# A change to a kernel

A Trainium2 kernel in Tile for eight cores. Each change is traced through the code before it is run; then its result is given, and at the end why.

## The inputs

From the reference program:

~~~python
kernel_name = 'mk_adj_resnorm_d4_adj_r2_9a5f46'
~~~

The reference program's inputs, by name, type and shape, before any split over the cores:

~~~text
x: bfloat16 [32, 256, 256]
adj: bfloat16 [32, 256, 256]
L0_gnn_W: bfloat16 [256, 256]
L0_gnn_b: bfloat16 [256]
L1_gnn_kernel: bfloat16 [256, 256]
L2_gnn_kernel: bfloat16 [256, 256]
L2_gnn_bias: bfloat16 [256]
L3_gnn_Wv: bfloat16 [256, 256]
L3_gnn_bv: bfloat16 [256]
L3_gnn_aw: bfloat16 [512, 1]
L3_gnn_ab: bfloat16 [1]
L3_gnn_Wk: bfloat16 [3, 256, 256]
L3_gnn_bk: bfloat16 [3, 256]
~~~

## The kernel

This version passes the check below. Lines that stand in the diff are not repeated here, as marked.

~~~python
import concourse.bass as bass
import concourse.tile as tile
from concourse import mybir
from concourse.masks import make_identity
ACT = mybir.ActivationFunctionType
OP = mybir.AluOpType
BF = mybir.dt.bfloat16
F32 = mybir.dt.float32
# ... lines 9 to 15 stand in the diff
class Op:
    __slots__ = ("name", "b", "opts", "reads", "writes", "bufs", "fn", "preds", "succs", "bl", "fin", "eng", "start")
    def __init__(self, name, b, opts, reads, writes, fn, bufs=()):
        self.name, self.b, self.opts, self.fn, self.bufs = name, b, opts, fn, tuple(bufs)
# ... lines 20 to 27 stand in the diff
        self.ops.append(Op(name, b, opts, reads, writes, fn, bufs))
    def order(self, bias):
        made, users = {}, {}
        for o in self.ops:
            for v in o.writes:
                made.setdefault(v, []).append(o)
            for q in o.bufs:
                users.setdefault(q, []).append(o)
        for o in self.ops:
            seen = set()
            for v in o.reads:
                for p in made.get(v, ()):
                    if p is not o and id(p) not in seen:
                        seen.add(id(p))
                        o.preds.append(p)
                        p.succs.append(o)
        done = {}
        def level(o):
            if id(o) not in done:
                done[id(o)] = min(o.opts.values()) + max((level(s) + self.HOP for s in o.succs), default=0.0)
            return done[id(o)]
        for o in self.ops:
            o.bl = level(o) + bias(o)
        free = {}
        bank_free = {i: 0.0 for i in range(NBANK)}
        left = {q: len(u) for q, u in users.items()}
        rel = {}
        todo, out = list(self.ops), []
        while todo:
            best = None
            for o in todo:
                if any(p.fin is None for p in o.preds):
                    continue
                need = [q for q in o.bufs if q not in self.bank]
                tb = 0.0
                if need:
                    fr = sorted(bank_free.values())
                    if len(fr) < len(need):
                        continue
                    tb = fr[len(need) - 1]
                pick = None
                for e, d in o.opts.items():
                    s = max(free.get(e, 0.0), tb)
                    for v in o.reads:
# ... lines 72 to 78 stand in the diff
                if best is None or key < best[0]:
                    best = (key, o, pick)
            _, o, (e, s, d) = best
            todo.remove(o)
            o.eng, o.start, o.fin = e, s, s + d
            free[e] = o.fin
            for q in o.bufs:
                if q not in self.bank:
                    i = min(bank_free, key=bank_free.get)
                    del bank_free[i]
                    self.bank[q] = i
                left[q] -= 1
                rel[q] = max(rel.get(q, 0.0), o.fin)
                if left[q] == 0:
                    bank_free[self.bank[q]] = rel[q] + self.HOP
# ... lines 94 to 99 stand in the diff
    G = Graph()
    with (
        tc.sbuf_pool(name="cst", bufs=1) as cst,
        tc.psum_pool(name="ps", bufs=1) as psp,
    ):
        names = set()
        def sb(name, shape, dt=BF):
            assert name not in names, name
            names.add(name)
            return cst.tile(shape, dt, name=name)
        nc.scalar.preload_act_table_set("natural_log_exp_and_others")
        A = [sb(f"A{b}", [128, 2, 256]) for b in range(NB)]
        x0 = [sb(f"x0_{b}", [128, 2, 256]) for b in range(NB)]
        W0 = sb("W0", [128, 2, 256])
        W1 = sb("W1", [128, 2, 256])
        W2 = sb("W2", [128, 2, 256])
        Wk = sb("Wk", [128, 3, 2, 256])
        Wv = sb("Wv", [128, 2, 256])
        aw = sb("aw", [128, 4])
        bv = sb("bv", [128, 2])
        ab = sb("ab", [128, 1])
        bL0 = sb("bL0", [128, 256])
        bL2 = sb("bL2", [1, 256])
        bk = sb("bk", [1, 3, 256])
        ident = sb("ident", [128, 128])
        make_identity(nc, ident[:])
        ones = sb("ones", [128, 128])
        nc.vector.memset(ones[:], 1.0)
        epsT = sb("epsT", [128, 1], F32)
# ... lines 129 to 134 stand in the diff
            return ins[name][b, :, :].rearrange("(p c) o -> p c o", p=128)
        q = [nc.sync, nc.scalar]
        loads = []
        loads += [("A0", A[0], bsrc("adj", 0)), ("x0_0", x0[0], bsrc("x", 0))]
        loads += [("A1", A[1], bsrc("adj", 1)), ("W0", W0, wsrc("L0_gnn_W"))]
        loads += [("x0_1", x0[1], bsrc("x", 1)), ("A2", A[2], bsrc("adj", 2))]
        loads += [("bL0", bL0, ins["L0_gnn_b"][:].unsqueeze(0).broadcast_to([128, 256]))]
        loads += [("x0_2", x0[2], bsrc("x", 2)), ("A3", A[3], bsrc("adj", 3)), ("x0_3", x0[3], bsrc("x", 3))]
        loads += [("W1", W1, wsrc("L1_gnn_kernel")), ("W2", W2, wsrc("L2_gnn_kernel")), ("Wv", Wv, wsrc("L3_gnn_Wv"))]
        loads += [("bL2", bL2, ins["L2_gnn_bias"][:].unsqueeze(0)), ("bk", bk, ins["L3_gnn_bk"][:, :].unsqueeze(0))]
        loads += [("aw", aw, ins["L3_gnn_aw"][:, :].rearrange("(s p) q -> p (s q)", p=128))]
        loads += [("bv", bv, ins["L3_gnn_bv"][:].rearrange("(s p) -> p s", p=128))]
        loads += [("ab", ab, ins["L3_gnn_ab"][:].unsqueeze(0).broadcast_to([128, 1]))]
        loads += [("Wk", Wk, ins["L3_gnn_Wk"][:, :, :].rearrange("k (c p) o -> p k c o", p=128))]
        for i, (nm, t, src) in enumerate(loads):
# ... lines 150 to 156 stand in the diff
            return P(buf)[:].rearrange("p (c f) -> p c f", c=2)
        def Pb(buf):
            return P(buf)[:].bitcast(BF)[:, 0:512].rearrange("p (c f) -> p c f", c=2)
        def copy(e, dst, src):
            if e == "ACT":
                nc.scalar.copy(dst, src)
            else:
# ... lines 164 to 169 stand in the diff
            return nc.vector if e == "DVE" else nc.gpsimd
        bs0, bsum = T("bs0", (1, 256)), T("bsum", (1, 256))
        WvT, bvb = T("WvT"), T("bvb", (128, 2, 128))
        us, u1p, u2b = T("us", (128, 8), F32), T("u1p", (128, 2, 2)), T("u2b", (128, 2, 128))
# ... lines 174 to 180 stand in the diff
        G.add("bsum", 0, {"Pool": 1200.0}, ["bk"], ["bsum"], f)
        def f(e):
            for fc in range(2):
                for oc in range(2):
                    nc.tensor.transpose(Pb("wvp")[:, oc, fc * 128:(fc + 1) * 128], Wv[:, fc, oc * 128:(oc + 1) * 128], ident[:])
        G.add("wvp", 0, {"PE": 2 * U}, ["Wv"], ["wvp"], f, ["wvp"])
        G.add("WvT", 0, EVW, ["wvp"], ["WvT"], lambda e: copy(e, WvT[:], Pb("wvp")), ["wvp"])
        def f(e):
            for oc in range(2):
# ... lines 190 to 212 stand in the diff
                      [f"{w}.{b}" for w in writes], fn, [f"{q}.{b}" for q in bufs])
            def p3(q):
                return P3(f"{q}.{b}")
            def pb(q):
# ... lines 217 to 227 stand in the diff
                    for mc in range(2):
                        nc.tensor.transpose(pb("atp")[:, mc, ncn * 128:(ncn + 1) * 128], A[b][:, ncn, :].rearrange("p (k c) -> p c k", c=2)[:, mc, :], ident[:])
            add("trA", {"PE": 2 * U}, [f"A{b}"], ["atp"], f, ["atp"])
            add("AT", EVW, ["atp"], ["AT"], lambda e: copy(e, AT[:], pb("atp")), ["atp"])
            def f(e):
                veng(e).tensor_tensor(out=xb[:], in0=x0[b][:], in1=bL0[:].unsqueeze(1).broadcast_to([128, 2, 256]), op=OP.add)
            add("xb", {"DVE": 335.0, "Pool": 1200.0}, [f"x0_{b}", "bL0"], ["xb"], f)
# ... lines 235 to 254 stand in the diff
            add("sp", {"PE": U}, ["sdb"], ["sp"], f, ["sp"])
# ... lines 256 to 346 stand in the diff
            xT, sjc = t("xT"), t("sjc", (128, 2, 2), F32)
            e1, e2, ee, al = t("e1"), t("e2"), t("ee"), t("al")
            Y2, Y1, PT = t("Y2"), t("Y1"), t("PT")
            de, dr, rbc = t("de", (128, 2), F32), t("dr", (128, 2)), t("rbc", (128, 256))
            for n in range(2):
                def f(e, n=n):
                    for fc in range(2):
                        nc.tensor.transpose(pb("xtp")[:, fc, n * 128:(n + 1) * 128], x3[:, n, fc * 128:(fc + 1) * 128], ident[:])
                add(f"xtp{n}", {"PE": U}, [f"x3{n}"], ["xtp"], f, ["xtp"])
            add("xT", EVW, ["xtp"], ["xT"], lambda e: copy(e, xT[:], pb("xtp")), ["xtp"])
# ... lines 357 to 418 stand in the diff
                cc.remote_dma_broadcast_einops(every[:, b, :, :], mine[:, b, :], remote_sem=cc.sems[b], repeat="R p f -> S p R f")
                cc.wait_inc(cc.sems[b], 16, acquire=[every[:, b, :, :]])
            add("send", {"Pool": 100.0}, ["x40", "x41"], ["every"], f)
            add("store", {"SP": 100.0}, ["every"], ["out"],
                lambda e: nc.sync.dma_start(out=out[:, :, :].rearrange("(r b) (p c) f -> b p r (c f)", b=NB, p=128)[b],
                                            in_=every[:, b, :, :]))
        for b in range(NB):
            batch(b)
        order = G.order(lambda o: 4000.0 * (NB - 1 - o.b))
        with tc.collective(replica_groups=[list(range(8))], shared_outs=[every[:]], sems=NB) as cc:
            with tc.manual_schedule(engines={mybir.EngineType.PE, mybir.EngineType.DVE, mybir.EngineType.Activation, mybir.EngineType.Pool, mybir.EngineType.SP}):
                for o in order:
                    o.fn(o.eng)
~~~

## The check

Each version is built for the chip and then run in the instruction-level simulator with its race detector on. The run must end, and the outputs must be finite and agree with the reference within bounds. A version can fail by a data race, a semaphore race, a deadlock, NaN or inf, wrong values, a read of memory that it has not written, or a refusal by the build. The simulator fills memory that was never written with NaN and refuses most reads of bytes that still belong to an earlier tile. Tile gives a tile its slot at its first write; tiles of one tag take their slots in the order in which the code first writes them, while other ready work may be reordered; a deadlock over slots is found when the kernel is built.

## Change 1, to the kernel above

~~~diff
--- before.py
+++ after.py
@@ -9,7 +9,9 @@
 MESH = ("core_a", "core_b", "hbm")
 EPS = 1e-5
 NB = 4
-NBANK = 7
+NBANK = 8
+Y0ACT = (0, 1, 2, 3)
+RACT = ()
 U = 120.0
 def input_shard_spec():
     return {"x": (MESH, None, None), "adj": (MESH, None, None)}
@@ -20,8 +22,8 @@
         self.reads, self.writes = tuple(reads), tuple(writes)
         self.preds, self.succs, self.fin = [], [], None
 class Graph:
-    LAT = {"SP": 0.0}
     HOP = 190.0
+    SAME = {"DVE": 130.0, "ACT": 145.0, "Pool": 110.0, "PE": 0.0, "SP": 0.0}
     def __init__(self):
         self.ops, self.release, self.bank = [], {}, {}
     def add(self, name, b, opts, reads, writes, fn, bufs=()):
@@ -72,7 +74,7 @@
                         if v in self.release:
                             s = max(s, self.release[v])
                     for p in o.preds:
-                        s = max(s, p.fin + (self.HOP if p.eng != e else 0.0))
+                        s = max(s, p.fin + (self.HOP if p.eng != e else self.SAME[e]))
                     if pick is None or s + d < pick[1] + pick[2]:
                         pick = (e, s, d)
                 key = (pick[1], -o.bl)
@@ -94,6 +96,21 @@
             out.append(o)
         out.sort(key=lambda o: o.start)
         return out
+    def warm(self, order, fn, until, gap):
+        res, t = [], 500.0
+        for o in order:
+            if o.eng == "PE":
+                hole = o.start - t
+                lim = gap if o.start > until else 150.0
+                while hole > lim:
+                    n = int(min(512, hole * (1.1 if o.start < until else 1.2)))
+                    w = Op("warm", 0, {"PE": 0.0}, (), (), lambda e, n=n: fn(n))
+                    w.eng = "PE"
+                    res.append(w)
+                    hole -= 430.0 if o.start < until else 10000.0
+                t = o.fin
+            res.append(o)
+        return res
 def kernel(tc, ins, outs):
     nc = tc.nc
     out = outs[0]
@@ -129,6 +146,12 @@
         nc.vector.memset(epsT[:], EPS)
         mine = sb("mine", [128, NB, 512])
         every = sb("every", [128, NB, 8, 512])
+        pw = sb("pw", [128, 4], F32)
+        pw2 = sb("pw2", [128, 4], F32)
+        nc.vector.memset(pw[:], 2.0)
+        nc.gpsimd.tensor_scalar(out=pw2[:, 0:2], in0=pw[:, 0:2], scalar1=EPS, scalar2=-0.5, op0=OP.add, op1=OP.pow)
+        nc.gpsimd.tensor_scalar(out=pw2[:, 2:4], in0=pw[:, 0:2], scalar1=-0.5, scalar2=None, op0=OP.pow)
+        nc.gpsimd.tensor_tensor(out=pw2[:, 0:2], in0=pw[:, 0:2], in1=pw2[:, 2:4], op=OP.mult)
         def wsrc(name):
             return ins[name][:, :].rearrange("(c p) o -> p c o", p=128)
         def bsrc(name, b):
@@ -150,7 +173,6 @@
             q[i % 2 if i < 4 else 0].dma_start(out=t[:], in_=src)
             G.release[nm] = 2150.0 + 400.0 * (i + 1) + (1000 if nm == "Wk" else 0)
         banks = [psp.tile([128, 512], F32, name=f"bank{i}") for i in range(NBANK)]
-        misc = psp.tile([128, 512], F32, name="misc")
         def P(buf):
             return banks[G.bank[buf]]
         def P3(buf):
@@ -164,6 +186,7 @@
                 nc.vector.tensor_copy(dst, src)
         EVH = {"ACT": 264.0, "DVE": 331.0}
         EVW = {"ACT": 478.0, "DVE": 331.0}
+        EVF = {"ACT": 478.0, "DVE": 598.0}
         def T(nm, shape=(128, 2, 256), dt=BF):
             return sb(nm, list(shape), dt)
         def veng(e):
@@ -174,7 +197,6 @@
         c2 = T("c2", (128, 1, 2), F32)
         abf = T("abf", (128, 1), F32)
         awv = aw[:].rearrange("p (s c) -> p c s", c=2)
-        up = misc[:, 64:72]
         def f(e):
             nc.gpsimd.tensor_tensor(out=bs0[:], in0=bk[:, 0, :], in1=bk[:, 1, :], op=OP.add)
             nc.gpsimd.tensor_tensor(out=bsum[:], in0=bs0[:], in1=bk[:, 2, :], op=OP.add)
@@ -190,23 +212,28 @@
                 nc.gpsimd.tensor_scalar(out=bvb[:, oc, :], in0=ones[:], scalar1=bv[:, oc:oc + 1], scalar2=None, op0=OP.mult)
         G.add("bvb", 0, {"Pool": 700.0}, ["bv"], ["bvb"], f)
         def f(e):
+            up = P("up")
             for fc in range(2):
                 for oc in range(2):
                     nc.tensor.matmul(up[:, 2 * fc:2 * fc + 2], lhsT=WvT[:, oc, fc * 128:(fc + 1) * 128], rhs=awv[:, oc, :], start=(oc == 0), stop=(oc == 1))
             for oc in range(2):
                 nc.tensor.matmul(up[:, 4:6], lhsT=bvb[:, oc, :], rhs=awv[:, oc, :], start=(oc == 0), stop=(oc == 1))
-        G.add("up", 0, {"PE": 170.0}, ["WvT", "bvb", "aw"], ["up"], f)
-        def f(e):
-            nc.vector.tensor_copy(us[:, 0:6], up[:, 0:6])
-            u = us[:, 0:4].rearrange("p (c s) -> p c s", s=2)
-            nc.vector.tensor_copy(u1p[:, :, 0], u[:, :, 0])
-            nc.vector.tensor_scalar(out=u1p[:, :, 1], in0=u[:, :, 0], scalar1=0.2, scalar2=None, op0=OP.mult)
+        G.add("up", 0, {"PE": 170.0}, ["WvT", "bvb", "aw"], ["up"], f, ["up"])
+        G.add("us", 0, {"DVE": 72.0}, ["up"], ["us"], lambda e: nc.vector.tensor_copy(us[:, 0:6], P("up")[:, 0:6]), ["up"])
+        usv = us[:, 0:4].rearrange("p (c s) -> p c s", s=2)
+        def f(e):
+            nc.gpsimd.tensor_copy(u1p[:, :, 0], usv[:, :, 0])
+            nc.gpsimd.tensor_scalar(out=u1p[:, :, 1], in0=usv[:, :, 0], scalar1=0.2, scalar2=None, op0=OP.mult)
+        G.add("u1p", 0, {"Pool": 350.0}, ["us"], ["uc"], f)
+        def f(e):
             for fc in range(2):
-                nc.vector.tensor_scalar(out=u2b[:, fc, :], in0=ones[:], scalar1=us[:, 2 * fc + 1:2 * fc + 2], scalar2=None, op0=OP.mult)
-            nc.vector.tensor_copy(abf[:], ab[:])
-            nc.vector.scalar_tensor_tensor(out=c2[:, 0, 0:1], in0=us[:, 4:5], scalar=us[:, 5:6], in1=abf[:], op0=OP.add, op1=OP.add)
-            nc.vector.tensor_scalar(out=c2[:, 0, 1:2], in0=c2[:, 0, 0:1], scalar1=0.2, scalar2=None, op0=OP.mult)
-        G.add("uc", 0, {"DVE": 750.0}, ["up", "ab"], ["uc"], f)
+                nc.gpsimd.tensor_scalar(out=u2b[:, fc, :], in0=ones[:], scalar1=us[:, 2 * fc + 1:2 * fc + 2], scalar2=None, op0=OP.mult)
+        G.add("u2b", 0, {"Pool": 1148.0}, ["us"], ["uc"], f)
+        G.add("abf", 0, {"Pool": 177.0}, ["ab"], ["abf"], lambda e: nc.gpsimd.tensor_copy(abf[:], ab[:]))
+        G.add("c1", 0, {"DVE": 130.0}, ["us", "abf"], ["c1"],
+              lambda e: nc.vector.scalar_tensor_tensor(out=c2[:, 0, 0:1], in0=us[:, 4:5], scalar=us[:, 5:6], in1=abf[:], op0=OP.add, op1=OP.add))
+        G.add("c2", 0, {"Pool": 177.0}, ["c1"], ["uc"],
+              lambda e: nc.gpsimd.tensor_scalar(out=c2[:, 0, 1:2], in0=c2[:, 0, 0:1], scalar1=0.2, scalar2=None, op0=OP.mult))
         def batch(b):
             def add(name, opts, reads, writes, fn, bufs=()):
                 G.add(f"{name}{b}", b, opts, [r if r in G.release or r in ("bsum", "uc") else f"{r}.{b}" for r in reads],
@@ -217,11 +244,9 @@
                 return Pb(f"{q}.{b}")
             def t(nm, shape=(128, 2, 256), dt=BF):
                 return sb(f"{nm}_{b}", list(shape), dt)
-            m0 = 16 * b
-            rp, sjp, dp = misc[:, m0:m0 + 2], misc[:, m0 + 2:m0 + 6].rearrange("p (m s) -> p m s", s=2), misc[:, m0 + 6:m0 + 8]
             xb, AT = t("xb"), t("AT")
             r, deg, epd = t("r", (128, 2), F32), t("deg", (128, 2), F32), t("epd", (128, 2), F32)
-            lg, ds = t("lg", (128, 2), F32), t("ds", (128, 2, 2), F32)
+            lg, ds = t("lg", (128, 2), F32), t("ds", (128, 2), F32)
             sdb, sdr = t("sdb", (128, 2)), t("sdr", (1, 256))
             def f(e):
                 for ncn in range(2):
@@ -235,20 +260,30 @@
             def f(e):
                 for ncn in range(2):
                     for mc in range(2):
-                        nc.tensor.matmul(rp[:, ncn:ncn + 1], lhsT=AT[:, mc, ncn * 128:(ncn + 1) * 128], rhs=ones[:, 0:1], start=(mc == 0), stop=(mc == 1))
-            add("rs", {"PE": 110.0}, ["AT"], ["rp"], f)
-            def f(e):
-                nc.vector.reciprocal(r[:], rp)
-                nc.vector.tensor_scalar(out=deg[:], in0=rp, scalar1=1.0, scalar2=None, op0=OP.add)
-            add("rdeg", {"DVE": 150.0}, ["rp"], ["r", "deg"], f)
+                        nc.tensor.matmul(P(f"rp.{b}")[:, ncn:ncn + 1], lhsT=AT[:, mc, ncn * 128:(ncn + 1) * 128], rhs=ones[:, 0:1], start=(mc == 0), stop=(mc == 1))
+            add("rs", {"PE": 110.0}, ["AT"], ["rp"], f, ["rp"])
+            def f(e):
+                nc.vector.reciprocal(r[:], P(f"rp.{b}")[:, 0:2])
+                nc.vector.tensor_scalar(out=deg[:], in0=P(f"rp.{b}")[:, 0:2], scalar1=1.0, scalar2=None, op0=OP.add)
+            add("rdeg", {"DVE": 150.0}, ["rp"], ["r", "deg"], f, ["rp"])
+            rd, AT2, dI = t("rd", (128, 2), F32), t("AT2"), t("dI", (128, 2, 128))
+            add("rd", {"DVE": 75.0}, ["deg"], ["rd"], lambda e: nc.vector.reciprocal(rd[:], deg[:]))
+            for mc in range(2):
+                def f(e, mc=mc):
+                    if e == "ACT":
+                        nc.scalar.mul(AT2[:, mc, :], AT[:, mc, :], rd[:, mc:mc + 1])
+                    else:
+                        veng(e).tensor_scalar(out=AT2[:, mc, :], in0=AT[:, mc, :], scalar1=rd[:, mc:mc + 1], scalar2=None, op0=OP.mult)
+                add(f"AT2{mc}", {"DVE": 130.0, "Pool": 527.0, "ACT": 358.0}, ["rd", "AT"], ["AT2"], f)
+                add(f"dI{mc}", {"DVE": 100.0, "Pool": 400.0}, ["rd"], ["AT2"],
+                    lambda e, mc=mc: veng(e).tensor_scalar(out=dI[:, mc, :], in0=ident[:], scalar1=rd[:, mc:mc + 1], scalar2=None, op0=OP.mult))
             add("epd", {"Pool": 130.0}, ["deg"], ["epd"],
                 lambda e: nc.gpsimd.tensor_scalar(out=epd[:], in0=deg[:], scalar1=EPS, scalar2=None, op0=OP.mult))
-            def f(e):
-                nc.scalar.activation(lg[:], deg[:], ACT.Ln)
-                nc.scalar.activation(ds[:, 0, :], lg[:], ACT.Exp, scale=-0.5)
-                nc.scalar.activation(ds[:, 1, :], lg[:], ACT.Exp, scale=0.5)
+            add("lg", {"ACT": 95.0}, ["deg"], ["lg"], lambda e: nc.scalar.activation(lg[:], deg[:], ACT.Ln))
+            def f(e):
                 nc.scalar.activation(sdb[:], lg[:], ACT.Exp, scale=0.5)
-            add("ds", {"ACT": 400.0}, ["deg"], ["ds", "sdb"], f)
+                nc.scalar.activation(ds[:], lg[:], ACT.Exp, scale=0.5)
+            add("ds", {"ACT": 190.0}, ["lg"], ["ds", "sdb"], f)
             def f(e):
                 for c in range(2):
                     nc.tensor.matmul(p3("sp")[0:1, 0, c * 128:(c + 1) * 128], lhsT=sdb[:, c:c + 1], rhs=ident[:], start=True, stop=True)
@@ -256,91 +291,97 @@
             add("sdr", EVH, ["sp"], ["sdr"], lambda e: copy(e, sdr[:], p3("sp")[0:1, 0, :]), ["sp"])
             def agg(L, xin, xn, W, Wn, diag=False, bias=None):
                 tT = t(f"tT{L}")
-                for fc in range(2):
-                    def f(e, fc=fc):
+                def f(e):
+                    for fc in range(2):
                         o = p3(f"t{L}")[:, fc, :]
                         for mc in range(2):
-                            nc.tensor.matmul(o, lhsT=xin[:, mc, fc * 128:(fc + 1) * 128], rhs=AT[:, mc, :], start=(mc == 0), stop=(mc == 1 and not diag))
+                            nc.tensor.matmul(o, lhsT=xin[:, mc, fc * 128:(fc + 1) * 128], rhs=(AT2 if diag else AT)[:, mc, :], start=(mc == 0), stop=(mc == 1 and not diag))
                         if diag:
                             for mc in range(2):
-                                nc.tensor.matmul(o[:, mc * 128:(mc + 1) * 128], lhsT=xin[:, mc, fc * 128:(fc + 1) * 128], rhs=ident[:], start=False, stop=(mc == 1))
-                    add(f"t{L}{fc}", {"PE": (3 if diag else 2) * U}, ["AT"] + xn, [f"t{L}{fc}"], f, [f"t{L}"])
-                    add(f"tT{L}{fc}", EVH, [f"t{L}{fc}"], [f"tT{L}{fc}"],
-                        lambda e, fc=fc: copy(e, tT[:, fc, :], p3(f"t{L}")[:, fc, :]), [f"t{L}"])
-                for n in range(2):
-                    def f(e, n=n):
+                                nc.tensor.matmul(o[:, mc * 128:(mc + 1) * 128], lhsT=xin[:, mc, fc * 128:(fc + 1) * 128], rhs=dI[:, mc, :], start=False, stop=(mc == 1))
+                add(f"t{L}", {"PE": (6 if diag else 4) * U}, ["AT2" if diag else "AT"] + xn, [f"t{L}"], f, [f"t{L}"])
+                add(f"tT{L}", EVF, [f"t{L}"], [f"tT{L}"], lambda e: copy(e, tT[:], p3(f"t{L}")), [f"t{L}"])
+                def f(e):
+                    for n in range(2):
                         o = p3(f"z{L}")[:, n, :]
                         for fc in range(2):
                             nc.tensor.matmul(o, lhsT=tT[:, fc, n * 128:(n + 1) * 128], rhs=W[:, fc, :], start=(fc == 0), stop=(fc == 1 and bias is None))
                         if bias is not None:
                             nc.tensor.matmul(o, lhsT=bias[0][0:1, n * 128:(n + 1) * 128], rhs=bias[1][0:1, :], start=False, stop=True)
-                    add(f"z{L}{n}", {"PE": (2 if bias is None else 3) * U}, [f"tT{L}0", f"tT{L}1", Wn] + (["sdr", "bL2"] if bias else []), [f"z{L}{n}"], f, [f"z{L}"])
-            def relu_add(L, zb, res, rn, y, halves):
-                if halves:
-                    for n in range(2):
-                        add(f"y{L}{n}", {"DVE": 335.0}, [f"{zb}{n}", *rn], [f"y{L}{n}"],
-                            lambda e, n=n: nc.vector.scalar_tensor_tensor(out=y[:, n, :], in0=p3(zb)[:, n, :], scalar=0.0, in1=res[:, n, :], op0=OP.max, op1=OP.add), [zb])
+                add(f"z{L}", {"PE": (4 if bias is None else 6) * U}, [f"tT{L}", Wn] + (["sdr", "bL2"] if bias else []), [f"z{L}"], f, [f"z{L}"])
+            def relu_add(L, zb, res, rn, y):
+                if (L, b) in RACT:
+                    w = t(f"w{L}")
+                    add(f"w{L}", {"ACT": 478.0}, [zb], [f"w{L}"], lambda e: nc.scalar.activation(w[:], p3(zb), ACT.Relu), [zb])
+                    add(f"y{L}", {"DVE": 335.0, "Pool": 1105.0}, [f"w{L}", *rn], [f"y{L}0", f"y{L}1"],
+                        lambda e: veng(e).tensor_tensor(out=y[:], in0=w[:], in1=res[:], op=OP.add))
                 else:
-                    add(f"y{L}", {"DVE": 602.0}, [f"{zb}0", f"{zb}1", *rn], [f"y{L}0", f"y{L}1"],
+                    add(f"y{L}", {"DVE": 602.0}, [zb, *rn], [f"y{L}0", f"y{L}1"],
                         lambda e: nc.vector.scalar_tensor_tensor(out=y[:], in0=p3(zb), scalar=0.0, in1=res[:], op0=OP.max, op1=OP.add), [zb])
             def stats(L, y, eps=None):
                 bst, mv = t(f"bst{L}", (128, 2, 6), F32), t(f"mv{L}", (128, 2, 2), F32)
-                lv, rs = t(f"lv{L}", (128, 2), F32), t(f"rsd{L}", (128, 2), F32)
+                lv, rs, nm = t(f"lv{L}", (128, 2), F32), t(f"rsd{L}", (128, 2), F32), t(f"nm{L}", (128, 2), F32)
                 for c in range(2):
-                    def f(e, c=c):
-                        nc.vector.bn_stats(out=bst[:, c, :], in_=y[:, c, :])
+                    add(f"bs{L}{c}", {"DVE": 335.0}, [f"y{L}{c}"], [f"bs{L}{c}"],
+                        lambda e, c=c: nc.vector.bn_stats(out=bst[:, c, :], in_=y[:, c, :]))
+                def f(e):
+                    for c in range(2):
                         nc.vector.bn_aggr(out=mv[:, c, :], in_=bst[:, c, :])
-                    add(f"st{L}{c}", {"DVE": 410.0}, [f"y{L}{c}"], [f"mv{L}{c}"], f)
+                add(f"mv{L}", {"DVE": 150.0}, [f"bs{L}0", f"bs{L}1"], [f"mv{L}"], f)
+                add(f"nm{L}", {"Pool": 177.0}, [f"mv{L}"], [f"nm{L}"],
+                    lambda e: nc.gpsimd.tensor_scalar(out=nm[:], in0=mv[:, :, 0], scalar1=-1.0, scalar2=None, op0=OP.mult))
                 if eps is None:
-                    def f(e):
-                        nc.scalar.activation(lv[:], mv[:, :, 1], ACT.Ln, bias=epsT[:], scale=1.0)
-                        nc.scalar.activation(rs[:], lv[:], ACT.Exp, scale=-0.5)
-                    add(f"rsd{L}", {"ACT": 290.0}, [f"mv{L}0", f"mv{L}1"], [f"rsd{L}"], f)
+                    add(f"lv{L}", {"ACT": 188.0}, [f"mv{L}"], [f"lv{L}"],
+                        lambda e: nc.scalar.activation(lv[:], mv[:, :, 1], ACT.Ln, bias=epsT[:], scale=1.0))
                 else:
                     ve = t(f"ve{L}", (128, 2), F32)
-                    add(f"ve{L}", {"DVE": 72.0}, [f"mv{L}0", f"mv{L}1", "epd"], [f"ve{L}"],
+                    add(f"ve{L}", {"DVE": 72.0}, [f"mv{L}", "epd"], [f"ve{L}"],
                         lambda e: nc.vector.tensor_tensor(out=ve[:], in0=mv[:, :, 1], in1=eps[:], op=OP.add))
-                    def f(e):
-                        nc.scalar.activation(lv[:], ve[:], ACT.Ln)
-                        nc.scalar.activation(rs[:], lv[:], ACT.Exp, scale=-0.5)
-                    add(f"rsd{L}", {"ACT": 190.0}, [f"ve{L}"], [f"rsd{L}"], f)
-                return mv, rs
-            def norm(nm, dst, L, y, mv, sc, scn):
-                nm_t = t(f"nm{nm}", (128, 2), F32)
+                    add(f"lv{L}", {"ACT": 95.0}, [f"ve{L}"], [f"lv{L}"], lambda e: nc.scalar.activation(lv[:], ve[:], ACT.Ln))
+                add(f"rsd{L}", {"ACT": 95.0}, [f"lv{L}"], [f"rsd{L}"], lambda e: nc.scalar.activation(rs[:], lv[:], ACT.Exp, scale=-0.5))
+                return (mv, nm), rs
+            def norm(nm, dst, L, y, mvn, sc, scn):
+                mv, neg = mvn
                 for c in range(2):
                     def f(e, c=c):
                         if e == "DVE":
                             nc.vector.tensor_scalar(out=dst[:, c, :], in0=y[:, c, :], scalar1=mv[:, c, 0:1], scalar2=sc[:, c:c + 1], op0=OP.subtract, op1=OP.mult)
                         else:
-                            nc.gpsimd.tensor_scalar(out=nm_t[:, c:c + 1], in0=mv[:, c, 0:1], scalar1=-1.0, scalar2=None, op0=OP.mult)
-                            nc.gpsimd.tensor_scalar(out=dst[:, c, :], in0=y[:, c, :], scalar1=nm_t[:, c:c + 1], scalar2=sc[:, c:c + 1], op0=OP.add, op1=OP.mult)
-                    add(f"{nm}{c}", {"DVE": 256.0, "Pool": 560.0}, [scn], [f"{nm}{c}"], f)
+                            nc.gpsimd.tensor_scalar(out=dst[:, c, :], in0=y[:, c, :], scalar1=neg[:, c:c + 1], scalar2=sc[:, c:c + 1], op0=OP.add, op1=OP.mult)
+                    add(f"{nm}{c}", {"DVE": 256.0, "Pool": 527.0}, [scn, f"nm{L}"], [f"{nm}{c}"], f)
             agg(0, x0[b], [f"x0_{b}"], W0, "W0")
             y0 = t("y0")
-            for n in range(2):
-                add(f"y0{n}", {"DVE": 396.0}, [f"z0{n}", "r", "xb"], [f"y0{n}"],
-                    lambda e, n=n: nc.vector.scalar_tensor_tensor(out=y0[:, n, :], in0=p3("z0")[:, n, :], scalar=r[:, n:n + 1], in1=xb[:, n, :], op0=OP.mult, op1=OP.add), ["z0"])
+            w0 = t("w0")
+            if b in Y0ACT:
+                for n in range(2):
+                    add(f"w0{n}", {"ACT": 358.0}, ["z0", "r"], [f"w0{n}"],
+                        lambda e, n=n: nc.scalar.mul(w0[:, n, :], p3("z0")[:, n, :], r[:, n:n + 1]), ["z0"])
+                    add(f"y0{n}", {"DVE": 201.0, "Pool": 623.0}, [f"w0{n}", "xb"], [f"y0{n}"],
+                        lambda e, n=n: veng(e).tensor_tensor(out=y0[:, n, :], in0=w0[:, n, :], in1=xb[:, n, :], op=OP.add))
+            else:
+                for n in range(2):
+                    add(f"y0{n}", {"DVE": 396.0}, ["z0", "r", "xb"], [f"y0{n}"],
+                        lambda e, n=n: nc.vector.scalar_tensor_tensor(out=y0[:, n, :], in0=p3("z0")[:, n, :], scalar=r[:, n:n + 1], in1=xb[:, n, :], op0=OP.mult, op1=OP.add), ["z0"])
             mv0, rs0 = stats(0, y0)
             x1 = t("x1")
             norm("x1", x1, 0, y0, mv0, rs0, "rsd0")
-            mk, mds = t("mk", (128, 2), F32), t("mds", (128, 2, 2), F32)
-            def f(e):
-                nc.gpsimd.tensor_scalar(out=mk[:], in0=mv0[:, :, 1], scalar1=0.0, scalar2=None, op0=OP.is_gt)
-                nc.gpsimd.tensor_tensor(out=mds[:], in0=ds[:], in1=mk[:].unsqueeze(1).broadcast_to([128, 2, 2]), op=OP.mult)
-            add("mask", {"Pool": 260.0}, ["mv00", "mv01", "ds"], ["mds"], f)
+            mk, mds = t("mk", (128, 2), F32), t("mds", (128, 2), F32)
+            add("mk", {"Pool": 177.0}, ["mv0"], ["mk"],
+                lambda e: nc.gpsimd.tensor_scalar(out=mk[:], in0=mv0[0][:, :, 1], scalar1=0.0, scalar2=None, op0=OP.is_gt))
+            add("mds", {"Pool": 150.0}, ["mk", "ds"], ["mds"],
+                lambda e: nc.gpsimd.tensor_tensor(out=mds[:], in0=ds[:], in1=mk[:], op=OP.mult))
             agg(1, x1, ["x10", "x11"], W1, "W1")
             y1 = t("y1")
-            relu_add(1, "z1", x1, ["x10", "x11"], y1, False)
+            relu_add(1, "z1", x1, ["x10", "x11"], y1)
             mv1, rs1 = stats(1, y1)
-            ra = t("ra", (128, 2, 2), F32)
+            ra = t("ra", (128, 2), F32)
             add("ra", {"DVE": 72.0}, ["rsd1", "mds"], ["ra"],
-                lambda e: nc.vector.tensor_tensor(out=ra[:], in0=mds[:], in1=rs1[:].unsqueeze(1).broadcast_to([128, 2, 2]), op=OP.mult))
-            xs, xq = t("xs"), t("xq")
-            norm("xs", xs, 1, y1, mv1, ra[:, 0, :], "ra")
-            norm("xq", xq, 1, y1, mv1, ra[:, 1, :], "ra")
-            agg(2, xs, ["xs0", "xs1"], W2, "W2", diag=True, bias=(sdr, bL2))
+                lambda e: nc.vector.tensor_tensor(out=ra[:], in0=mds[:], in1=rs1[:], op=OP.mult))
+            xq = t("xq")
+            norm("xq", xq, 1, y1, mv1, ra, "ra")
+            agg(2, xq, ["xq0", "xq1"], W2, "W2", diag=True, bias=(sdr, bL2))
             y2 = t("y2")
-            relu_add(2, "z2", xq, ["xq0", "xq1"], y2, False)
+            relu_add(2, "z2", xq, ["xq0", "xq1"], y2)
             mv2, rs2 = stats(2, y2, epd)
             x3 = t("x3")
             norm("x3", x3, 2, y2, mv2, rs2, "rsd2")
@@ -357,62 +398,64 @@
             def f(e):
                 for mc in range(2):
                     for fc in range(2):
-                        nc.tensor.matmul(sjp[:, mc, :], lhsT=xT[:, fc, mc * 128:(mc + 1) * 128], rhs=u1p[:, fc, :], start=(fc == 0), stop=(fc == 1))
+                        nc.tensor.matmul(P(f"zp.{b}")[:, 256 + 2 * mc:258 + 2 * mc], lhsT=xT[:, fc, mc * 128:(mc + 1) * 128], rhs=u1p[:, fc, :], start=(fc == 0), stop=(fc == 1))
                 for fc in range(2):
                     nc.tensor.matmul(p3("zp")[:, 0, :], lhsT=u2b[:, fc, :], rhs=xT[:, fc, :], start=(fc == 0), stop=(fc == 1))
             add("zp", {"PE": 110.0 + 2 * U}, ["xT", "uc"], ["sj", "zp"], f, ["zp"])
             add("sjc", {"DVE": 72.0}, ["sj"], ["sjc"],
-                lambda e: nc.vector.tensor_tensor(out=sjc[:], in0=sjp, in1=c2[:].broadcast_to([128, 2, 2]), op=OP.add))
+                lambda e: nc.vector.tensor_tensor(out=sjc[:], in0=P(f"zp.{b}")[:, 256:260].rearrange("p (m s) -> p m s", s=2), in1=c2[:].broadcast_to([128, 2, 2]), op=OP.add), ["zp"])
             for mc in range(2):
                 add(f"e1{mc}", {"ACT": 358.0}, ["zp", "sjc"], [f"e1{mc}"],
                     lambda e, mc=mc: nc.scalar.activation(e1[:, mc, :], p3("zp")[:, 0, :], ACT.Exp, bias=sjc[:, mc, 0:1], scale=1.0), ["zp"])
                 add(f"e2{mc}", {"ACT": 358.0}, ["zp", "sjc"], [f"e2{mc}"],
                     lambda e, mc=mc: nc.scalar.activation(e2[:, mc, :], p3("zp")[:, 0, :], ACT.Exp, bias=sjc[:, mc, 1:2], scale=0.2), ["zp"])
             for mc in range(2):
-                def f(e, mc=mc):
-                    nc.vector.tensor_tensor(out=ee[:, mc, :], in0=e1[:, mc, :], in1=e2[:, mc, :], op=OP.max)
-                    nc.vector.tensor_tensor(out=al[:, mc, :], in0=ee[:, mc, :], in1=AT[:, mc, :], op=OP.mult)
-                add(f"al{mc}", {"DVE": 400.0}, [f"e1{mc}", f"e2{mc}", "AT"], [f"al{mc}"], f)
-            for mc in range(2):
-                def f(e, mc=mc):
+                add(f"ee{mc}", {"DVE": 201.0}, [f"e1{mc}", f"e2{mc}"], [f"ee{mc}"],
+                    lambda e, mc=mc: veng(e).tensor_tensor(out=ee[:, mc, :], in0=e1[:, mc, :], in1=e2[:, mc, :], op=OP.max))
+                add(f"al{mc}", {"DVE": 201.0, "Pool": 623.0}, [f"ee{mc}", "AT"], [f"al{mc}"],
+                    lambda e, mc=mc: veng(e).tensor_tensor(out=al[:, mc, :], in0=ee[:, mc, :], in1=AT[:, mc, :], op=OP.mult))
+            def f(e):
+                for mc in range(2):
                     for fc in range(2):
                         nc.tensor.matmul(p3("Y2p")[:, mc, :], lhsT=xT[:, fc, mc * 128:(mc + 1) * 128], rhs=Wk[:, 2, fc, :], start=(fc == 0), stop=(fc == 1))
-                add(f"Y2p{mc}", {"PE": 2 * U}, ["xT", "Wk"], [f"Y2p{mc}"], f, ["Y2p"])
-                add(f"Y2{mc}", EVH, [f"Y2p{mc}"], [f"Y2{mc}"], lambda e, mc=mc: copy(e, Y2[:, mc, :], p3("Y2p")[:, mc, :]), ["Y2p"])
+            add("Y2p", {"PE": 4 * U}, ["xT", "Wk"], ["Y2p"], f, ["Y2p"])
+            add("Y2", EVF, ["Y2p"], ["Y2"], lambda e: copy(e, Y2[:], p3("Y2p")), ["Y2p"])
             def f(e):
                 for n in range(2):
                     for mc in range(2):
-                        nc.tensor.matmul(dp[:, n:n + 1], lhsT=al[:, mc, n * 128:(n + 1) * 128], rhs=ones[:, 0:1], start=(mc == 0), stop=(mc == 1))
-            add("d", {"PE": 110.0}, ["al0", "al1"], ["dp"], f)
-            def f(e):
-                nc.vector.tensor_scalar(out=de[:], in0=dp, scalar1=1e-12, scalar2=None, op0=OP.add)
+                        nc.tensor.matmul(P(f"dp.{b}")[:, n:n + 1], lhsT=al[:, mc, n * 128:(n + 1) * 128], rhs=ones[:, 0:1], start=(mc == 0), stop=(mc == 1))
+            add("d", {"PE": 110.0}, ["al0", "al1"], ["dp"], f, ["dp"])
+            add("de", {"DVE": 75.0}, ["dp"], ["de"],
+                lambda e: nc.vector.tensor_scalar(out=de[:], in0=P(f"dp.{b}")[:, 0:2], scalar1=1e-12, scalar2=None, op0=OP.add), ["dp"])
+            def f(e):
                 with nc.allow_low_precision(reason="matmul operand"):
                     nc.vector.reciprocal(dr[:], de[:])
-            add("dr", {"DVE": 150.0}, ["dp"], ["dr"], f)
+            add("dr", {"DVE": 75.0}, ["de"], ["dr"], f)
             def f(e):
                 for c in range(2):
                     nc.tensor.matmul(p3("rbp")[:, 0, c * 128:(c + 1) * 128], lhsT=dr[:, c:c + 1].broadcast_to([128, 128]), rhs=ident[:], start=True, stop=True)
             add("rbp", {"PE": U}, ["dr"], ["rbp"], f, ["rbp"])
             add("rbc", EVH, ["rbp"], ["rbc"], lambda e: copy(e, rbc[:], p3("rbp")[:, 0, :]), ["rbp"])
-            add("PT", {"DVE": 335.0}, ["rbc", "al0", "al1"], ["PT"],
-                lambda e: nc.vector.tensor_tensor(out=PT[:], in0=al[:], in1=rbc[:].unsqueeze(1).broadcast_to([128, 2, 256]), op=OP.mult))
+            add("PT", {"DVE": 335.0, "Pool": 1105.0}, ["rbc", "al0", "al1"], ["PT"],
+                lambda e: veng(e).tensor_tensor(out=PT[:], in0=al[:], in1=rbc[:].unsqueeze(1).broadcast_to([128, 2, 256]), op=OP.mult))
             def hop(k, Y, yn, nm, bias=None):
-                for n in range(2):
-                    def f(e, n=n):
-                        o = p3(nm)[:, n, :]
+                def f(e):
+                    for n in range(2):
                         for fc in range(2):
-                            nc.tensor.matmul(o, lhsT=xT[:, fc, n * 128:(n + 1) * 128], rhs=Wk[:, k, fc, :], start=(fc == 0), stop=False)
+                            nc.tensor.matmul(p3(nm)[:, n, :], lhsT=xT[:, fc, n * 128:(n + 1) * 128], rhs=Wk[:, k, fc, :], start=(n == 0 and fc == 0), stop=False)
                         if bias is not None:
-                            nc.tensor.matmul(o, lhsT=ones[0:1, :], rhs=bias[:], start=False, stop=False)
+                            nc.tensor.matmul(p3(nm)[:, n, :], lhsT=ones[0:1, :], rhs=bias[:], start=False, stop=False)
+                add(f"{nm}x", {"PE": (4 if bias is None else 6) * U}, ["xT", "Wk"] + (["bsum"] if bias is not None else []), [f"{nm}x"], f, [nm])
+                def f(e):
+                    for n in range(2):
                         for mc in range(2):
-                            nc.tensor.matmul(o, lhsT=PT[:, mc, n * 128:(n + 1) * 128], rhs=Y[:, mc, :], start=False, stop=(mc == 1))
-                    add(f"{nm}{n}", {"PE": (4 if bias is None else 5) * U}, ["xT", "Wk", "PT", f"{yn}0", f"{yn}1"] + (["bsum"] if bias is not None else []), [f"{nm}{n}"], f, [nm])
+                            nc.tensor.matmul(p3(nm)[:, n, :], lhsT=PT[:, mc, n * 128:(n + 1) * 128], rhs=Y[:, mc, :], start=False, stop=(n == 1 and mc == 1))
+                add(nm, {"PE": 4 * U}, [f"{nm}x", "PT", yn], [nm], f, [nm])
             hop(1, Y2, "Y2", "p1")
-            for n in range(2):
-                add(f"Y1{n}", EVH, [f"p1{n}"], [f"Y1{n}"], lambda e, n=n: copy(e, Y1[:, n, :], p3("p1")[:, n, :]), ["p1"])
+            add("Y1", EVF, ["p1"], ["Y1"], lambda e: copy(e, Y1[:], p3("p1")), ["p1"])
             hop(0, Y1, "Y1", "p0", bsum)
             y3 = t("y3")
-            relu_add(3, "p0", x3, ["x30", "x31"], y3, b == NB - 1)
+            relu_add(3, "p0", x3, ["x30", "x31"], y3)
             mv3, rs3 = stats(3, y3)
             norm("x4", mine[:, b, :].rearrange("p (c f) -> p c f", c=2), 3, y3, mv3, rs3, "rsd3")
             def f(e):
~~~

### Trace

1. Hunks in order.
- Constants: `NBANK` 7→8, `Y0ACT`, `RACT`.
- Graph: `LAT` goes, `SAME` comes; the start-time formula changes; `warm` is added.
- Setup: tiles `pw`, `pw2` and three Pool instructions; the `misc` bank is dropped.
- Global chain: `EVF`; `up` moves to a scheduled bank; `uc` splits into `us`, `u1p`, `u2b`, `abf`, `c1`, `c2`.
- Per batch, front: `rp` gets a bank; new `rd`, `AT2`, `dI`; `ds` shrinks to [128,2].
- `agg`, `relu_add`, `stats`, `norm` are regrouped; `w0` comes, `xs` goes.
- Attention: `sj` moves into columns 256:260 of `zp`, `dp` gets a bank, and `hop` splits into `{nm}x` and `nm`.

2. PSUM space. Before, 7 banks plus `misc` made 8 tiles of 512 fp32, or 2048 bytes each. Now `banks` has 8 and `misc` is gone, so the total stays 16384 bytes per partition. Remaining users of `misc`: `up`, `rp`, `sjp` and `dp` are all rewritten as `P("up")`, `P(f"rp.{b}")`, `P(f"zp.{b}")` and `P(f"dp.{b}")`, each op listing its buffer. No printed line still names `misc`.

3. `warm` needs a function that writes some bank. Is it called? The printed tail still has `order = G.order(...)` followed by `for o in order`. No printed line calls it, so it is dead code. `self.SAME[e]` has keys for DVE, ACT, Pool, PE and SP, which covers every engine in the options.

4. Pool setup. `pw` is memset to 2.0 over all four columns; `pw2[:, 0:2]` and `pw2[:, 2:4]` are written before the `tensor_tensor` reads `pw2[:, 2:4]`. All are in SBUF, the partitions match, and Tile orders the DVE memset against Pool. Values are finite: 2^-0.5. Whether `OP.pow` is accepted on Pool is something the Trainium skill does not say; it is a residual build risk.

5. Global chain. `us[:, 0:6]` comes from `P("up")[:, 0:6]`: three column pairs, each a complete two-matmul group. A later `start` clears bits, not finished data. `u1p` and `u2b` read `us`; `c1` reads columns 4 and 5 plus `abf`; `c2` reads `c1`. The three final writers all declare `uc`, and `zp` reads `uc`, so all are scheduled before it. Every Pool operand is in SBUF; the PSUM copy is on DVE. Closed.

6. Layer-2 algebra. Formerly `xs` carried d^-0.5 and `xq` d^+0.5. Now only `xq` exists, and `t2` uses `AT2 = AT*rd` and `dI = ident*rd`, with rd = 1/deg. The scale must be indexed by the contracted node m. `rp[:, ncn]` puts node (p, ncn) on partition p; AT's partition and `mc` index node (k, mc); `rd[:, mc:mc+1]` therefore matches. d^0.5/d = d^-0.5, so the product equals the former one, with bf16 rounding moved from `xs` to `AT2`. `ds[:]` is now `Exp(0.5*lg)`, the former second half. `mds` and `ra` are [128,2], and `ra[:, c:c+1]` is a legal scalar. `dI0`, `dI1`, `AT20` and `AT21` all write `AT2`, which `t2` reads. Closed.

7. `agg` runs both fc in one op and one bank. For fc=0: mc=0 starts, mc=1 adds, then the two `dI` matmuls add to columns 0:128 and 128:256. fc=1 then starts on columns 256:512. That clears the bank's bits, but fc=0 is complete. The `z` groups with bias also close within each n before the next start.

8. `hop` leaves groups open across two ops. Trip n=0, fc=0 has `start=True`; n=0, fc=1 adds; n=1, fc=0 has `start=False`. Does n=1 pick up stale sums from the bank's previous user? The Trainium skill's PSUM page says `first_mm` clears the bits of the whole 2 KiB bank over the written quadrants; with M=128 that is all four. Columns 256:512 therefore overwrite on n=1, fc=0 and add on fc=1. For `p0`, the `bsum` matmul adds. The second op adds PT·Y to both halves. Could another op's start in that bank intervene? `left[q]` reaches zero only after `p1`/`Y1`, or `p0`/`y3`, so the bank is not reassigned. The missing stop on n=0 has no hardware effect according to the same page. Closed.

9. `zp` bank. `sj` mc=0 writes 256:258, mc=1 writes 258:260, then columns 0:256 are written. Each group completes before the next start. `sjc` on DVE reads 256:260; the four exps on ACT read 0:256 but also need `sjc`. DVE and ACT are therefore ordered on that bank by data. `sjc` lists `zp` as its buffer, so the bank stays held.

10. Bank exhaustion in `order`. Is there hold-and-wait? `p1x` and `p0x` need only `xT`, `Wk` (and `bsum`), yet their banks stay held until `p1`/`Y1` and `p0`/`y3`, which wait for `PT`, and `PT` first needs fresh banks for `zp`, `dp` and `rbp`. Four batches times two is 8, all the banks; then every op with a new buffer hits `continue` and `best` stays None. That requires batch 3 to reach `xT` before batch 0 gets its `rbp` bank. Ties favour batch 0 by 12000 through `bias`. Batch 0 needs very roughly 5 µs from `xT` to `PT`. Before `xT` each batch needs about 5 to 6 µs of DVE: three times 820 for statistics, 1204 for y1 and y2, 402 for y0, then norms. Batch 3 at lowest priority thus lands well after batch 0's `PT`. This estimate argues against the jam without proving it exactly.

11. Other shared buffers. `up`, `rp`, `dp`, `sp`, `rbp`, `t`, `z` and `Y2p` are each drained by ops that need no second new bank. They free themselves. Emission order is sorted by start, and predecessors finish earlier, so no consumer is emitted before its producer; Tile adds the waits and serialises bank pairs across engines.

12. `stats` and `norm`. `bs{L}0` and `bs{L}1` feed `mv{L}`, which feeds `nm{L}` on Pool and `lv{L}` on ACT (for L=2 through `ve2` on DVE). `norm` reads `scn` and `nm{L}`; on Pool it computes (y + neg)*sc, which equals DVE's (y − mean)*sc. `mv0` is now a tuple, and `mk` uses `mv0[0][:, :, 1]`. Tile names `nm0_b`, `w0_b`, `rd_b`, `AT2_b` and `dI_b` do not clash with the printed names.

13. `y0`: `(0,1,2,3)` puts every batch on the ACT path. `nc.scalar.mul(w0, z0, r)` reads PSUM with a [128,1] scale, a per-partition operand the ScalarE page allows; `y0` then adds `xb` in SBUF on DVE or Pool. PT and `al` on Pool likewise touch SBUF only. `dr` keeps its low-precision permission, and `rd` is F32.

14. Weighing: no fault was established. Left over are the bank jam of step 10 and Pool's `pow` in step 4. The riskiest new access is `hop`'s n=1 matmul without a start, closed by `start=(n == 0 and fc == 0)` together with the bank-wide clearing. The forecast is a pass.

Verdict before the run: it passes the check (chance of passing: 80 in 100).

### Result

The version was refused by the build.

~~~text
AssertionError: tensor_scalar on nc.gpsimd: op0=add and op1=pow must each be one of bypass, add, subtract, mult, max, min, is_equal, is_gt, is_ge, is_le, is_lt, the Pool engine's TENSOR_SCALAR op set (neuron-cc: NCC_IXCG966 "Instruction engine check failed (Pool)"; a bit-vector op pair is a Vector-engine-only form there, NCC_IBIR766). not_equal and the bit-vector ops run on nc.vector.tensor_scalar; divide, pow, mod and abs_max on neither engine's tensor_scalar
~~~

## Trying a fix

Step 4 left `OP.pow` on Pool as an open build risk; the message confirms it. Its op0=add and op1=pow belong to the first `pw2` instruction; the second repeats pow. Neither engine's tensor_scalar takes pow, and no later printed line reads `pw2`, so the unused `pw` block goes out.

~~~diff
--- before.py
+++ after.py
@@ -147,10 +147,4 @@
         mine = sb("mine", [128, NB, 512])
         every = sb("every", [128, NB, 8, 512])
-        pw = sb("pw", [128, 4], F32)
-        pw2 = sb("pw2", [128, 4], F32)
-        nc.vector.memset(pw[:], 2.0)
-        nc.gpsimd.tensor_scalar(out=pw2[:, 0:2], in0=pw[:, 0:2], scalar1=EPS, scalar2=-0.5, op0=OP.add, op1=OP.pow)
-        nc.gpsimd.tensor_scalar(out=pw2[:, 2:4], in0=pw[:, 0:2], scalar1=-0.5, scalar2=None, op0=OP.pow)
-        nc.gpsimd.tensor_tensor(out=pw2[:, 0:2], in0=pw[:, 0:2], in1=pw2[:, 2:4], op=OP.mult)
         def wsrc(name):
             return ins[name][:, :].rearrange("(c p) o -> p c o", p=128)
~~~

With the block gone, no printed instruction uses pow; the remaining Pool tensor_scalar ops are add, mult and is_gt, all in the message's set. The kernel's results never used `pw2`, and SBUF use only shrinks. The refusal came early in the build, so a later fault may have been hidden: the bank jam of step 10 over the 8 banks, or the open groups in `hop`. Both look sound by the trace, so a pass is likely. Chance of passing: 82 in 100.

The patched version passed the check.

The run confirms that the build accepts the version without the `pw` block and that it passes the check; it was not run on a chip. The patch cures the fault by removing the refused instruction and the second one that uses `pow`. It gives up the `pow` setup, its memset and the multiply, whose results no later printed line reads. The forecast calls the bank jam sound by the trace; step 10 argued against it "without proving it exactly".

## Why change 1 failed

The deciding rule comes from the message: a `tensor_scalar` on Pool is checked op by op against a fixed set when the kernel is built, whether or not its result is ever used. Before the change, the printed Pool `tensor_scalar` calls used only `add`, `mult` and `is_gt`, all in that set. The second `tensor_scalar` falls under the same rule, but the build stopped before it.

On a chip. The build refuses this version, so no program exists and nothing reaches a chip.

The trace in hindsight. Step 4 went wrong in how it weighed what it found. It reached the exact lines, computed "Values are finite: 2^-0.5", and left the acceptance of `OP.pow` on Pool as "a residual build risk", while step 14 forecast a pass. Legality of op and engine was the open question, and the finite value did not bear on it. The two new lines were the odd ones out among the printed Pool `tensor_scalar` calls. That contrast does not prove a refusal; the op list in the message does.

Step 4's figure also covers only the second line: the first would give (2 + 1e-5)^-0.5.

Step 10's bank jam did not materialise in the patched version, which keeps those lines; the build and run got past `G.order`. Its timing estimate was never the deciding point.

To carry over. When a change adds a `tensor_scalar` on Pool, check each of `op0` and `op1` against that engine's op set: `pow` is refused there, and by the message on the Vector engine's `tensor_scalar` too, even where the result is never used.
